# A change to a kernel

A Trainium2 kernel in Tile. Each change is traced through the code before it is run; then its result is given, and at the end why.

## The inputs

The reference program's inputs, by name, type and shape:

~~~text
x: float32 [16, 256, 320]
ctx_2048: float32 [16, 256, 512]
fside_S_0: float32 [256]
L0_xattn_Wq: float32 [320, 320]
L0_xattn_Wk: float32 [512, 320]
L0_xattn_Wv: float32 [512, 320]
L0_xattn_Wk_ip: float32 [512, 320]
L0_xattn_Wv_ip: float32 [512, 320]
L0_xattn_Wout: float32 [320, 320]
L0_xattn_bout: float32 [320]
L1_xattn_W_q: float32 [320, 320]
L1_xattn_W_k: float32 [512, 320]
L1_xattn_W_v: float32 [512, 320]
L1_xattn_W_k_ip: float32 [512, 320]
L1_xattn_W_v_ip: float32 [512, 320]
L1_xattn_W_out: float32 [320, 320]
L1_xattn_b_out: float32 [320]
~~~

## The kernel

This version passes the check below. Parts that the changes do not touch are left out, as marked.

~~~python
# ... lines 1 to 3 stand in the diff
from concourse import mybir
from concourse.masks import make_identity
from concourse._compat import with_exitstack
F32 = mybir.dt.float32
FR = mybir.dt.float32r
AF = mybir.ActivationFunctionType
ALU = mybir.AluOpType
AX = mybir.AxisListType
PSUM = bass.MemoryType.PSUM
DRAM = bass.MemoryType.DRAM
B = 16
S = 256
H = 20
HP = 24
D = 16
CP = 384
E = 512
T0 = 77
NIP = 4
T1 = S - NIP
DUP = S // 2 - NIP
SCALE = 0.25
EPS2 = 1e-24
NG = H // 4
KS0 = 127
KS1 = 100
XROW = 48
@with_exitstack
def xattn2(
# ... lines 33 to 46 left out
    wq1_d: bass.AP,
    wk1_d: bass.AP,
    wki1_d: bass.AP,
    wv1_d: bass.AP,
    wvi1_d: bass.AP,
    wo1_d: bass.AP,
    bo1_d: bass.AP,
    ind0_d: bass.AP,
# ... lines 55 to 60 stand in the diff
    f = lambda ap: ap.bitcast(F32)
    mm = nc.tensor.matmul
    def dma(out, in_):
        nc.sync.dma_start(*(f(ap) if ap.dtype == FR else ap for ap in (out, in_)))
    def after(late, early):
        tc.add_manual_dep(
            late.ins,
            early.ins.name,
            mybir.DependencyInfo(mybir.DependencyClass.NoSync, mybir.DependencyReason.DATA),
            reason="order in a bank",
        )
    const = ctx.enter_context(tc.tile_pool(name="const", bufs=1))
    dram = ctx.enter_context(tc.tile_pool(name="dram", bufs=1, space=DRAM))
    ps = ctx.enter_context(tc.tile_pool(name="ps", bufs=2, space=PSUM))
    BANKS = {"G": 1, "Y": 1}
    def bank(tag):
        return ps.tile([128, 512], F32, tag=tag, name=tag, bufs=BANKS.get(tag, 2))
    ident = const.tile([128, 128], F32, tag="ident", name="ident")
    make_identity(nc, ident)
    ident_r = const.tile([128, 128], FR, tag="ident_r", name="ident_r")
    nc.scalar.copy(ident_r, ident)
    mk = const.tile([128, 8], F32, tag="mk", name="mk")
    dma(mk, mk_d)
# ... lines 84 to 99 stand in the diff
        dma(raw, w_d.rearrange("(k p) n -> p k n", p=128))
# ... lines 101 to 106 stand in the diff
        first = last = None
        for i, (k, a, b) in enumerate(terms):
# ... lines 109 to 128 stand in the diff
            o = kp[:, m * 64 : (m + 1) * 64]
            a, z = prod(o, wki1, cip, 4, lambda t, s, k: t[:, s, k, m * 128 : (m + 1) * 128], lambda t, s, k: t[:, s, k, :])
            if prev is not None:
                after(a, prev)
            prev = z
# ... lines 134 to 155 stand in the diff
        rn = p1.tile([128, 64], F32, tag="rn", name="rn", bufs=1)
        nc.vector.tensor_copy(rn, rp[:, :64])
# ... lines 158 to 166 stand in the diff
            for t, c in ((0, 0), (1, 1), (4, 2)):
                nc.vector.tensor_scalar_add(vst[i][:, t, :, 16], vst[i][:, t, :, 16], tmask[:, c : c + 1])
            for t in (2, 3):
                nc.vector.memset(vst[i][:, t, :, 16], 1.0)
# ... lines 171 to 187 stand in the diff
                    for w, lo, hi, skip in parts:
                        n = hi - lo
                        kp = bank("ST"[m % 2])[:, : 2 * n]
                        prod(kp, w, ct, 4, lambda t, s, k: t[:, s, k, ms], lambda t, s, k: t[:, s, k, :, lo:hi])
                        ov = kp.rearrange("p (b t) -> p b t", b=2)[:, :, skip:]
                        o = slice(lo + skip, hi)
                        nc.scalar.copy(kst[0][:, m, :, o], ov)
                        nc.vector.tensor_sub(kst[1][:, m, :, o], ov, f(kst[0][:, m, :, o]))
                if l == 1:
                    for s in range(2):
                        nc.gpsimd.tensor_copy(
                            kst[s][:, :, :, T1:],
                            f(kip[:, s, :, 8 * c : 8 * (c + 1)]).rearrange("p m (b n) -> p m b n", b=2),
                        )
                for b in range(2):
                    for r, s in ((0, 0), (1, 0), (2, 1)):
                        dma(
                            kd[l][2 * c + b, r].rearrange("(m p) t -> p m t", p=128), kst[s][:, :, b, :]
                        )
# ... lines 207 to 212 stand in the diff
                    (2, wvi0, 128, 1.0),
                    (3, wv1, 0, 1.0),
                    (4, wv1, DUP, tmask[:, 2:3]),
                ):
                    vp = bank("GY"[t % 2])
                    prod(
                        vp[:, :320], ct, w, 4, lambda x, s, k: x[:, s, k, b, lo : lo + 128], lambda x, s, k: x[:, s, k, :]
                    )
# ... lines 221 to 230 left out
                ga, gb = gp
# ... lines 232 to 254 left out
                nc.vector.scalar_tensor_tensor(
                    G[:, 5, :], gb[:, 0:128], tmask[:, 2:3], f(G[:, 2, :]), op0=ALU.mult, op1=ALU.subtract
                )
                nc.vector.tensor_scalar_mul(G[:, 5, :], f(G[:, 5, :]), 2.0)
                nc.vector.scalar_tensor_tensor(
                    G[:, 6, 4:], gb[:, 128:T1], tmask[:, 2:3], f(G[:, 3, 4:]), op0=ALU.mult, op1=ALU.subtract
                )
                dma(gd[bb], G.rearrange("p g n -> p (g n)"))
    wp = ctx.enter_context(tc.tile_pool(name="wp", bufs=1))
# ... lines 264 to 273 stand in the diff
        nc.scalar.copy(ind1r, ind1)
        for i in range(NR):
            nc.gpsimd.memset(f(qs[1][i]), 0.0)
            nc.gpsimd.memset(f(ks[1][i]), 0.0)
            dma(ks[1][i][96:100], ind1r)
# ... lines 279 to 303 stand in the diff
            nc.scalar.copy(qh[:, 0, m], pp)
            nc.vector.tensor_sub(qh[:, 1, m], pp, f(qh[:, 0, m]))
        yield from project(wq[l], a, evac)
        qd = dram.tile([3, CP, S], F32, tag=f"qd{l}", name=f"qd{l}", bufs=2)
        for r, s in ((0, 0), (1, 1), (2, 0)):
            dma(qd[r].rearrange("(m p) t -> p m t", p=128), qh[:, s])
        return qh, qd
    def stack_rows(d):
        return d.rearrange("r (d h) t -> (r d) h t", h=HP)
    def load_x(b):
        x = w2.tile([128, 3, S], F32, tag="x", name="x")
# ... lines 315 to 332 stand in the diff
            tp = w2.tile([128, T0], F32, tag="tp", name="tp")
            zs = w2.tile([128, 1], F32, tag="zs", name="zs")
            nc.scalar.activation(tp, sp, AF.Exp, bias=mx, scale=SCALE, accum_out=zs)
            nc.vector.reciprocal(zs, zs)
            nc.vector.tensor_scalar_mul(tp, tp, zs)
            tps.append(tp)
            yield 1000
# ... lines 340 to 346 stand in the diff
        rs = w2.tile([128, 2, S], FR, tag="rs", name="rs")
        rp = bank("G").rearrange("p (t q) -> p t q", t=2)
        prev = None
        for t in range(2):
            a = mm(rp[:, t], mh[:, 0, t * 128 : (t + 1) * 128], tph[:, 1], start=True, stop=False)
            if prev is not None:
                after(a, prev)
# ... lines 354 to 361 stand in the diff
        dma(Q[0:XROW], stack_rows(qd)[:, hs])
        dma(K[0:XROW], stack_rows(kd[0][b])[:, hs])
        dma(Q[XROW : XROW + T0], tph[:, 0:1].to_broadcast([T0, 4, S]))
        dma(K[XROW:KS0], md[b, 0].unsqueeze(1).to_broadcast([79, 4, S]))
        mn = w2.tile([128, 2, 2, 4], FR, tag="mn0", name="mn0")
        for t in range(2):
            for p in range(2):
                sp = bank("S").rearrange("p (h t) -> p h t", h=2)
                for j in range(2):
                    mm(
                        sp[:, j],
                        Q[: XROW + T0, 2 * p + j, t * 128 : (t + 1) * 128],
                        K[: XROW + T0, 2 * p + j],
                        start=True,
                        stop=True,
                    )
                nc.vector.tensor_reduce(mn[:, t, 0, 2 * p : 2 * p + 2], sp[:, :, :T0], axis=AX.X, op=ALU.max)
                nc.vector.tensor_reduce(mn[:, t, 1, 2 * p : 2 * p + 2], sp[:, :, T0:], axis=AX.X, op=ALU.max)
                yield 230
        mp = bank("G")
        for t in range(2):
            mm(mp[:8, t * 128 : (t + 1) * 128], mn[:, t].rearrange("p a h -> p (a h)"), ident_r, start=True, stop=True)
        mt = w2.tile([8, S], FR, tag="mt0", name="mt0")
        nc.scalar.copy(mt, mp[:8, :S])
        mdr = dram.tile([2, 4, S], F32, tag="mdr", name="mdr", bufs=3)
        dma(mdr.rearrange("a h t -> (a h) t"), mt)
# ... lines 388 to 431 stand in the diff
        nc.vector.reciprocal(rz, nt[:, :, :, 16])
        nc.vector.tensor_mul(rz[:, 1], rz[:, 1], mk)
# ... lines 434 to 447 stand in the diff
            )
        yield from project(wo[l], hh, evac)
        return y
    def maxima1(b, g, qd):
        hs = slice(4 * g, 4 * g + 4)
        i = (b * NG + g) % NR
# ... lines 454 to 461 stand in the diff
                sp = bank("S").rearrange("p (h t) -> p h t", h=2)
                for j in range(2):
                    mm(
                        sp[:, j],
                        Q[:96, 2 * p + j, t * 128 : (t + 1) * 128],
                        K[:96, 2 * p + j],
                        start=True,
                        stop=True,
                    )
                nc.vector.tensor_reduce(mn[:, t, 2 * p : 2 * p + 2], sp[:, :, :T1], axis=AX.X, op=ALU.max)
                yield 230
        mp = bank("G")
        for t in range(2):
            mm(mp[:4, t * 128 : (t + 1) * 128], mn[:, t], ident_r, start=True, stop=True)
        mt = w2.tile([4, 1, S], FR, tag="mt1", name="mt1")
# ... lines 477 to 538 stand in the diff
        nc.scalar.activation(a, a, AF.Exp, scale=SCALE)
        z4 = small(1, "z4")
# ... lines 541 to 631 stand in the diff
    x, c = a["x"], a["ctx_2048"]
# ... lines 633 to 668 stand in the diff
    return [np.ascontiguousarray(o[k], dtype=np.float32) for k in _ORDER]
def kernel(**inputs):
    import numpy as _np
    import concourse.bacc as _bacc
    from concourse.bass_utils import run_bass_kernel_spmd as _run
    nc = _bacc.Bacc("TRN2", target_bir_lowering=False, num_devices=1)
    arrays, args = {}, []
    for name, a in zip(_ORDER, _layout(_np, inputs)):
        arrays[f"in_{name}_dram"] = a
        args.append(nc.dram_tensor(f"in_{name}_dram", a.shape, F32, kind="ExternalInput").ap())
    args.append(nc.dram_tensor("out_0_dram", (B, CP, S), F32, kind="ExternalOutput").ap())
# ... lines 680 to 684 left out
~~~

## The check

Each version is built for the chip and then run in the instruction-level simulator with its race detector on. The run must end, and the outputs must be finite and agree with the reference within bounds. A version can fail by a data race, a semaphore race, a deadlock, NaN or inf, wrong values, a read of memory that it has not written, or a refusal by the build. The simulator fills memory that was never written with NaN and refuses most reads of bytes that still belong to an earlier tile. Tile gives a tile its slot at its first write; tiles of one tag take their slots in the order in which the code first writes them, while other ready work may be reordered; a deadlock over slots is found when the kernel is built. The race detector takes semaphore waits and drains, with what follows from them, as order. Queue order serves between TensorE's matmuls and transposes, except in the row-tile case below; on another engine it does not order a compute instruction's write after an earlier compute instruction's read, whatever the distance. It also counts as data races, when nothing orders them, two engines on one PSUM bank and 32-partition quadrant, reads included; two matmuls from different row tiles of one tiling mode into one bank and quadrant; and two Pool instructions in which different Q7 cores both read or both write the same 16 partitions, the cores being counted from each operand's start partition. A wait on an engine's compute instruction covers its earlier compute instructions. Most reads of SBUF or PSUM bytes last written under another tensor's name are refused, padding included.

## Change 1, to the kernel above

~~~diff
--- before.py
+++ after.py
@@ -1,3 +1,4 @@
+import heapq
 from contextlib import ExitStack
 import concourse.bass as bass
 import concourse.tile as tile
@@ -55,6 +56,7 @@
     ind1_d: bass.AP,
     tmask_d: bass.AP,
     bmask_d: bass.AP,
+    kmask_d: bass.AP,
     out_d: bass.AP,
 ):
     nc = tc.nc
@@ -84,16 +86,16 @@
     bo = const.tile([128, 2, 3], F32, tag="bo", name="bo")
     dma(bo[:, 0, :], bo0_d)
     dma(bo[:, 1, :], bo1_d)
-    tmask = const.tile([128, 3], F32, tag="tmask", name="tmask")
+    tmask = const.tile([128, 7], F32, tag="tmask", name="tmask")
     dma(tmask, tmask_d)
-    bmask = const.tile([128, CP], F32, tag="bmask", name="bmask")
-    dma(bmask, bmask_d)
-    vip = const.tile([64, CP], F32, tag="vip", name="vip")
     kd = [dram.tile([B, 3, CP, S], F32, name=f"kd{l}") for l in range(2)]
     vd = dram.tile([B, 128, 5 * H * 32], F32, name="vd")
     gd = dram.tile([B, 128, 7 * 128], F32, name="gd")
+    bdd = dram.tile([B, 128, CP], F32, name="bdd")
+    kid = dram.tile([B, 128, 2 * CP], F32, name="kid")
+    x1d = dram.tile([B, CP, S], F32, name="x1d")
     md = dram.tile([B, 2, 79, S], F32, name="md")
-    def load_w(pool, w_d, n, tag, keep=None):
+    def load_w(pool, w_d, n, tag, keep=None, half=None):
         rows = w_d.shape[0]
         kt = rows // 128
         raw = pool.tile([128, 4, CP], F32, tag="wraw", name="wraw", bufs=2)[:, :kt, :n]
@@ -101,6 +103,8 @@
         hl = (keep or pool).tile([128, 2, kt, n], FR, tag=tag, name=tag, bufs=1)
         nc.scalar.copy(hl[:, 0], raw)
         nc.vector.tensor_sub(hl[:, 1], raw, f(hl[:, 0]))
+        if half is not None:
+            nc.vector.tensor_scalar_mul(hl[:, 1, 2], f(hl[:, 1, 2]), half)
         return hl
     def prod(out, lhs, rhs, kt, lsel, rsel):
         terms = [(k, a, b) for k in range(kt) for a, b in ((0, 0), (0, 1), (1, 0))]
@@ -109,20 +113,23 @@
             last = mm(out, lsel(lhs, a, k), rsel(rhs, b, k), start=i == 0, stop=i == len(terms) - 1)
             first = first or last
         return first, last
-    with tc.tile_pool(name="p1", bufs=2) as p1:
-        wk0 = load_w(p1, wk0_d, CP, "wk0")
-        wki0 = load_w(p1, wki0_d, CP, "wki0")
-        wk1 = load_w(p1, wk1_d, CP, "wk1")
-        wv0 = load_w(p1, wv0_d, 320, "wv0")
-        wvi0 = load_w(p1, wvi0_d, 320, "wvi0")
-        wv1 = load_w(p1, wv1_d, 320, "wv1")
-        cipT = p1.tile([128, 4, 64], F32, tag="cipT", name="cipT", bufs=1)
+    with ExitStack() as p1s:
+        p1 = p1s.enter_context(tc.tile_pool(name="p1", bufs=2))
+        p0s = tc.tile_pool(name="p0", bufs=1)
+        p0 = p0s.__enter__()
+        wk0 = load_w(p0, wk0_d, CP, "wk0", p1)
+        wki0 = load_w(p0, wki0_d, CP, "wki0", p1)
+        wk1 = load_w(p0, wk1_d, CP, "wk1", p1)
+        wv0 = load_w(p0, wv0_d, 320, "wv0", p1)
+        wvi0 = load_w(p0, wvi0_d, 320, "wvi0", p1)
+        wv1 = load_w(p0, wv1_d, 320, "wv1", p1)
+        cipT = p0.tile([128, 4, 64], F32, tag="cipT", name="cipT", bufs=1)
         dma(cipT, cipT_d.rearrange("(k p) n -> p k n", p=128))
         cip = p1.tile([128, 2, 4, 64], FR, tag="cip", name="cip", bufs=1)
         nc.scalar.copy(cip[:, 0], cipT)
         nc.vector.tensor_sub(cip[:, 1], cipT, f(cip[:, 0]))
         kip = p1.tile([128, 2, 3, 64], FR, tag="kip", name="kip", bufs=1)
-        wki1 = load_w(p1, wki1_d, CP, "wtmp")
+        wki1 = load_w(p0, wki1_d, CP, "wtmp")
         kp = bank("G")
         prev = None
         for m in range(3):
@@ -134,22 +141,27 @@
         kpv = kp[:, :192].rearrange("p (m n) -> p m n", n=64)
         nc.scalar.copy(kip[:, 0], kpv)
         nc.vector.tensor_sub(kip[:, 1], kpv, f(kip[:, 0]))
-        wvi1 = load_w(p1, wvi1_d, CP, "wtmp")
+        wvi1 = load_w(p0, wvi1_d, CP, "wtmp")
         vp = bank("G")
         prod(vp[:64, :CP], cip, wvi1, 4, lambda t, s, k: t[:, s, k, :], lambda t, s, k: t[:, s, k, :])
+        vip = p1.tile([64, CP], F32, tag="vip", name="vip", bufs=1)
         nc.vector.tensor_copy(vip, vp[:64, :CP])
-        cipn = p1.tile([64, E], F32, tag="cipn", name="cipn", bufs=1)
+        bmask = p1.tile([128, CP], F32, tag="bmask", name="bmask", bufs=1)
+        dma(bmask, bmask_d)
+        kmask = p1.tile([128, 3, 32], F32, tag="kmask", name="kmask", bufs=1)
+        dma(kmask, kmask_d.rearrange("(m p) c -> p m c", p=128))
+        cipn = p0.tile([64, E], F32, tag="cipn", name="cipn", bufs=1)
         dma(cipn, cip_d)
-        sq = p1.tile([64, E], F32, tag="sq", name="sq", bufs=1)
+        sq = p0.tile([64, E], F32, tag="sq", name="sq", bufs=1)
         nc.vector.tensor_mul(sq, cipn, cipn)
-        nrm = p1.tile([64, 1], F32, tag="nrm", name="nrm", bufs=1)
+        nrm = p0.tile([64, 1], F32, tag="nrm", name="nrm", bufs=1)
         nc.vector.tensor_reduce(nrm, sq, axis=AX.X, op=ALU.add)
         nc.scalar.activation(nrm, nrm, AF.Sqrt)
         nc.vector.tensor_scalar_max(nrm, nrm, 1e-12)
         nc.vector.reciprocal(nrm, nrm)
-        dg = p1.tile([64, 64], F32, tag="dg", name="dg", bufs=1)
+        dg = p0.tile([64, 64], F32, tag="dg", name="dg", bufs=1)
         nc.vector.tensor_scalar_mul(dg, ident[:64, :64], nrm)
-        ones = p1.tile([64, 128], F32, tag="ones", name="ones", bufs=1)
+        ones = p0.tile([64, 128], F32, tag="ones", name="ones", bufs=1)
         nc.vector.memset(ones, 1.0)
         rp = bank("G")
         mm(rp[:, :64], ones, dg, start=True, stop=True)
@@ -158,9 +170,9 @@
         vst = [p1.tile([128, 5, H, 32], F32, tag=f"vst{i}", name=f"vst{i}", bufs=1) for i in range(2)]
         gst = [p1.tile([128, 7, 128], FR, tag=f"gst{i}", name=f"gst{i}", bufs=1) for i in range(2)]
         mst = [p1.tile([79, 2, S], FR, tag=f"mst{i}", name=f"mst{i}", bufs=1) for i in range(2)]
-        ind0 = p1.tile([2, S], F32, tag="ind0", name="ind0", bufs=1)
+        ind0 = p0.tile([2, S], F32, tag="ind0", name="ind0", bufs=1)
         dma(ind0, ind0_d)
-        ind0r = p1.tile([2, S], FR, tag="ind0r", name="ind0r", bufs=1)
+        ind0r = p0.tile([2, S], FR, tag="ind0r", name="ind0r", bufs=1)
         nc.scalar.copy(ind0r, ind0)
         for i in range(2):
             nc.gpsimd.memset(vst[i], 0.0)
@@ -171,17 +183,19 @@
             nc.gpsimd.memset(f(gst[i]), 0.0)
             nc.gpsimd.memset(f(mst[i]), 0.0)
             dma(mst[i][77:79, 0, :], ind0r)
+        p0s.__exit__(None, None, None)
+        pl = p1s.enter_context(tc.tile_pool(name="pl", bufs=2))
         for c in range(B // 2):
-            craw = p1.tile([128, 4, 2 * S], F32, tag="craw", name="craw", bufs=1)
+            craw = pl.tile([128, 4, 2 * S], F32, tag="craw", name="craw", bufs=1)
             dma(
                 craw, cT_d[:, 2 * c * S : 2 * (c + 1) * S].rearrange("(k p) n -> p k n", p=128)
             )
-            ct = p1.tile([128, 2, 4, 2, S], FR, tag="ct", name="ct")
+            ct = pl.tile([128, 2, 4, 2, S], FR, tag="ct", name="ct")
             flat = ct.rearrange("p s k b t -> p s k (b t)")
             nc.scalar.copy(flat[:, 0], craw)
             nc.vector.tensor_sub(flat[:, 1], craw, f(flat[:, 0]))
             for l in range(2):
-                kst = [p1.tile([128, 3, 2, S], FR, tag=f"kst{s}", name=f"kst{s}") for s in range(2)]
+                kst = [pl.tile([128, 3, 2, S], FR, tag=f"kst{s}", name=f"kst{s}") for s in range(2)]
                 for m in range(3):
                     ms = slice(m * 128, (m + 1) * 128)
                     parts = ((wk0, 0, 78, 0), (wki0, 76, S, 1)) if l == 0 else ((wk1, 0, T1, 0),)
@@ -207,6 +221,21 @@
             for b in range(2):
                 bb = 2 * c + b
                 V, G, M = vst[b], gst[b], mst[b]
+                kb = pl.tile([128, 2, 3, 32, NIP], FR, tag="kb", name="kb", bufs=1)
+                for s in range(2):
+                    nc.vector.tensor_mul(
+                        kb[:, s],
+                        f(kip[:, s, :, 4 * bb : 4 * bb + 4]).unsqueeze(2).to_broadcast([128, 3, 32, NIP]),
+                        kmask.unsqueeze(3).to_broadcast([128, 3, 32, NIP]),
+                    )
+                dma(kid[bb], kb.rearrange("p s m c n -> p (s m c n)"))
+                sel = pl.tile([64, 32, NIP], F32, tag="sel", name="sel", bufs=1)
+                nc.gpsimd.tensor_copy(sel, ident[:64, 4 * bb : 4 * bb + 4].unsqueeze(1).to_broadcast([64, 32, NIP]))
+                bp = bank("G")
+                mm(bp[:, :CP], sel.rearrange("p a n -> p (a n)"), vip, start=True, stop=True)
+                bd = pl.tile([128, CP], F32, tag="bd", name="bd", bufs=1)
+                nc.vector.tensor_mul(bd, bp[:, :CP], bmask)
+                dma(bdd[bb], bd)
                 for t, w, lo, sc in (
                     (0, wv0, 0, tmask[:, 0:1]),
                     (1, wvi0, 0, tmask[:, 1:2]),
@@ -264,10 +293,9 @@
     NR = 2
     qs = [[wp.tile([128, 4, S], FR, tag=f"qs{l}{i}", name=f"qs{l}{i}") for i in range(NR)] for l in range(2)]
     ks = [[wp.tile([128, 4, S], FR, tag=f"ks{l}{i}", name=f"ks{l}{i}") for i in range(NR)] for l in range(2)]
-    kip = [wp.tile([48, 4, 32], F32, tag=f"kip{i}", name=f"kip{i}") for i in range(2)]
     with tc.tile_pool(name="p2", bufs=1) as p2:
-        wq = [load_w(p2, w, CP, f"wq{l}", wp) for l, w in enumerate((wq0_d, wq1_d))]
-        wo = [load_w(p2, w, CP, f"wo{l}", wp) for l, w in enumerate((wo0_d, wo1_d))]
+        wq = [load_w(p2, w, CP, f"wq{l}", wp, tmask[:, 3:4]) for l, w in enumerate((wq0_d, wq1_d))]
+        wo = [load_w(p2, w, CP, f"wo{l}", wp, tmask[:, 4:5]) for l, w in enumerate((wo0_d, wo1_d))]
         ind1 = p2.tile([4, 4, S], F32, tag="ind1", name="ind1")
         dma(ind1, ind1_d)
         ind1r = p2.tile([4, 4, S], FR, tag="ind1r", name="ind1r")
@@ -279,25 +307,26 @@
     zone = wp.tile([128, 32], F32, tag="zone", name="zone")
     nc.vector.memset(zone, 0.0)
     nc.vector.memset(zone[:, 21:22], 4.0)
-    for i in range(2):
-        nc.gpsimd.memset(kip[i], 0.0)
-    pip = [wp.tile([128, 8, 32], F32, tag=f"pip{i}", name=f"pip{i}") for i in range(2)]
+    pip = [wp.tile([128, 8, 32], F32, tag="pip", name="pip")]
     hsn = [wp.tile([128, 3, 8, 2, 16], F32, tag=f"hsn{i}", name=f"hsn{i}") for i in range(2)]
-    for i in range(2):
-        nc.gpsimd.memset(pip[i], 0.0)
-        nc.gpsimd.memset(hsn[i], 0.0)
+    nc.gpsimd.memset(pip[0], 0.0)
     w2 = ctx.enter_context(tc.tile_pool(name="w2", bufs=2))
-    def split(src, name, eng):
-        hl = w2.tile([128, 2, 3, S], FR, tag="hl", name=name)
-        nc.scalar.copy(hl[:, 0], src)
-        eng.tensor_sub(hl[:, 1], src, f(hl[:, 0]))
+    def split(src, neg, eng):
+        hl = w2.tile([128, 5, S], FR, tag="hl", name="hl")
+        nc.scalar.copy(hl[:, 0:3], src)
+        eng.tensor_sub(hl[:, 3:5], src[:, 0:2], f(hl[:, 0:2]))
+        nc.vector.scalar_tensor_tensor(
+            hl[:, 2], f(hl[:, 2]), neg, src[:, 2], op0=ALU.mult, op1=ALU.add
+        )
         return hl
     def project(w, a, evac):
+        terms = [(s, k, t) for k in range(2) for s, t in ((0, k), (0, 3 + k), (1, k))] + [(0, 2, 2), (1, 2, 2)]
         for m in range(3):
             pp = bank("G")[:, :S]
-            prod(pp, w, a, 3, lambda t, s, k: t[:, s, k, m * 128 : (m + 1) * 128], lambda t, s, k: t[:, s, k, :])
+            for i, (s, k, t) in enumerate(terms):
+                mm(pp, w[:, s, k, m * 128 : (m + 1) * 128], a[:, t], start=i == 0, stop=i == len(terms) - 1)
             evac(m, pp)
-            yield 1000
+            yield 900
     def queries(l, a):
         qh = w2.tile([128, 2, 3, S], FR, tag="q", name="q", bufs=1)
         def evac(m, pp):
@@ -315,18 +344,24 @@
         dma(x, xT_d[b].rearrange("(k p) t -> p k t", p=128))
         return x
     def before0(b, x):
-        xs = split(x, "xs", nc.gpsimd)
+        xs = split(x, tmask[:, 5:6], nc.gpsimd)
         qh, qd = yield from queries(0, xs)
-        kt = w2.tile([128, 2, 3, T0 + 1], FR, tag="kt", name="kt", bufs=1)
+        kt = w2.tile([128, 3, 2, T0 + 1], FR, tag="kt", name="kt", bufs=1)
         for s, r in ((0, 0), (1, 2)):
-            dma(kt[:, s], kd[0][b, r].rearrange("(m p) t -> p m t", p=128)[:, :, : T0 + 1])
+            dma(kt[:, :, s], kd[0][b, r].rearrange("(m p) t -> p m t", p=128)[:, :, : T0 + 1])
         mh = w2.tile([T0, 2, S], FR, tag="mh", name="mh", bufs=1)
         dma(mh, md[b].rearrange("s p t -> p s t")[:T0])
         tps = []
         for t in range(2):
             sf = bank("G")
-            sp = sf[:, :T0]
-            prod(sf[:, : T0 + 1], qh, kt, 3, lambda x_, s, k: x_[:, s, k, t * 128 : (t + 1) * 128], lambda x_, s, k: x_[:, s, k, :])
+            N = T0 + 1
+            for k in range(3):
+                qt = lambda h: qh[:, h, k, t * 128 : (t + 1) * 128]
+                mm(sf[:, : 2 * N], qt(0), kt[:, k].rearrange("p s n -> p (s n)"), start=k == 0, stop=False)
+                mm(sf[:, :N], qt(1), kt[:, k, 0], start=False, stop=k == 2)
+            sp = w2.tile([128, T0], F32, tag="sp", name="sp")
+            nc.scalar.copy(sp, sf[:, N : N + T0])
+            nc.vector.tensor_add(sp, sp, sf[:, :T0])
             mx = w2.tile([128, 1], F32, tag="mx", name="mx")
             nc.vector.tensor_reduce(mx, sp, axis=AX.X, op=ALU.max)
             nc.vector.tensor_scalar_mul(mx, mx, -SCALE)
@@ -340,7 +375,7 @@
         tpp = bank("G")
         for t in range(2):
             nc.tensor.transpose(tpp[:T0, t * 128 : (t + 1) * 128], tps[t], ident)
-        tph = w2.tile([T0, 2, S], FR, tag="tph", name="tph")
+        tph = w2.tile([T0, 2, S], FR, tag="tph", name="tph", bufs=1)
         nc.scalar.copy(tph[:, 0], tpp[:T0, :S])
         nc.vector.tensor_sub(tph[:, 1], tpp[:T0, :S], f(tph[:, 0]))
         yield 500
@@ -354,8 +389,8 @@
             prev = mm(rp[:, t], mh[:, 1, t * 128 : (t + 1) * 128], tph[:, 0], start=False, stop=True)
         nc.scalar.copy(rs, rp)
         yield 500
-        return x, qd, tph, rs
-    def maxima0(b, g, qd, tph):
+        return qd, tph, rs
+    def maxima0(b, g, qd, tph, _):
         hs = slice(4 * g, 4 * g + 4)
         i = (b * NG + g) % NR
         Q, K = qs[0][i], ks[0][i]
@@ -388,44 +423,58 @@
         dma(Q[XROW + T0 : KS0], mdr)
         yield 200
         return Q, K
-    def heads0(b, g, Q, K, rs, v, hn):
-        P = [w2.tile([128, 2, 2, S], F32, tag="P0", name="P0", bufs=3) for _ in range(2)]
-        for p in range(2):
+    def heads0(b):
+        rs, hn = get("o0", b)[2], hsn[0]
+        P = {}
+        pv = None
+        for i in range(2 * NG + 1):
+            g, p = divmod(i, 2)
+            if g < NG:
+                Q, K = get("m0", b, g)
+                P[i] = w2.tile([128, 2, 2, S], F32, tag="P0", name="P0", bufs=3)
             for t in range(2):
-                st = bank("T").rearrange("p (h t) -> p h t", h=2)
-                mm(st, ident_r, rs[:, t : t + 1].to_broadcast([128, 2, S]), start=True, stop=False)
-                two = [
-                    mm(
-                        st[:, j],
-                        K[:KS0, 2 * p + j, t * 128 : (t + 1) * 128],
-                        Q[:KS0, 2 * p + j],
-                        start=False,
-                        stop=j == 1,
-                    )
-                    for j in range(2)
-                ]
-                after(two[1], two[0])
-                nc.scalar.activation(P[p][:, t], st, AF.Exp, scale=SCALE)
-                yield 450
-        pv = bank("P")
-        prev = None
-        for vt, t, o in ((0, 0, 0), (1, 0, S), (2, 1, S)):
-            this = []
-            for s in range(4):
-                this.append(
-                    mm(
-                        pv[32 * s : 32 * s + 32, o : o + S],
-                        v[:, vt, 4 * g + s],
-                        P[s // 2][:, t, s % 2],
-                        start=vt < 2,
-                        stop=vt != 1,
-                    )
-                )
-            if vt == 1:
-                for s in range(4):
-                    after(this[s], prev[s])
-            prev = this
-            yield 500
+                if g < NG:
+                    st = bank("T").rearrange("p (h t) -> p h t", h=2)
+                    mm(st, ident_r, rs[:, t : t + 1].to_broadcast([128, 2, S]), start=True, stop=False)
+                    two = [
+                        mm(
+                            st[:, j],
+                            K[:KS0, 2 * p + j, t * 128 : (t + 1) * 128],
+                            Q[:KS0, 2 * p + j],
+                            start=False,
+                            stop=j == 1,
+                        )
+                        for j in range(2)
+                    ]
+                    after(two[1], two[0])
+                    nc.scalar.activation(P[i][:, t], st, AF.Exp, scale=SCALE)
+                    yield 450
+                if p == 0 and g > 0:
+                    if t == 0:
+                        pv = bank("P")
+                        first = values0(b, g - 1, pv, get("v0", b), P, 0)
+                        yield 500
+                    else:
+                        second = values0(b, g - 1, pv, get("v0", b), P, 1)
+                        for s in range(4):
+                            after(second[s], first[s])
+                        yield 500
+                        values0(b, g - 1, pv, get("v0", b), P, 2)
+                        yield 500
+                        settle0(g - 1, pv, hn)
+    def values0(b, g, pv, v, P, vt):
+        t, o = ((0, 0), (0, S), (1, S))[vt]
+        return [
+            mm(
+                pv[32 * s : 32 * s + 32, o : o + S],
+                v[:, vt, 4 * g + s],
+                P[2 * g + s // 2][:, t, s % 2],
+                start=vt < 2,
+                stop=vt != 1,
+            )
+            for s in range(4)
+        ]
+    def settle0(g, pv, hn):
         nt = w2.tile([128, 2, 8, 32], F32, tag="nt0", name="nt0")
         nc.vector.transpose(nt.rearrange("p a f c -> p (a f c)"), pv)
         rz = w2.tile([128, 2, 8], F32, tag="rz0", name="rz0")
@@ -434,14 +483,16 @@
         tmp = w2.tile([128, 2, 8, 16], F32, tag="tmp", name="tmp")
         nc.vector.tensor_mul(tmp, nt[:, :, :, 0:16], rz.unsqueeze(3).to_broadcast([128, 2, 8, 16]))
         nc.gpsimd.tensor_add(hn[:, g // 2, :, g % 2], tmp[:, 0], tmp[:, 1])
-    def finish(l, hn, resid, extra):
+        if g == NG - 1:
+            nc.gpsimd.tensor_copy(hn[:, 2, :, 1], hn[:, 2, :, 0])
+    def finish(l, hn, resid, extra=None):
         hT = w2.tile([128, 3, S], F32, tag="hT", name="hT", bufs=1)
         for p in range(3):
             nc.vector.transpose(hT[:, p], hn[:, p].rearrange("p f r d -> p (f r d)"))
         if extra is not None:
             yield from extra(hT)
-        hh = split(hT, "hh", nc.vector)
-        y = resid if l else w2.tile([128, 3, S], F32, tag="y", name="y")
+        hh = split(hT, tmask[:, 6:7], nc.vector)
+        y = resid
         def evac(m, pp):
             nc.vector.scalar_tensor_tensor(
                 y[:, m], pp, bo[:, l, m : m + 1], resid[:, m], op0=ALU.add, op1=ALU.add
@@ -454,8 +505,6 @@
         Q, K = qs[1][i], ks[1][i]
         dma(Q[0:XROW], stack_rows(qd)[:, hs])
         dma(K[0:XROW], stack_rows(kd[1][b])[:, hs])
-        ki = kip[i]
-        nc.gpsimd.tensor_copy(ki[:, :, 22:26], f(K[0:XROW, :, T1:S]))
         mn = w2.tile([128, 2, 4], FR, tag="mn1", name="mn1")
         for t in range(2):
             for p in range(2):
@@ -477,62 +526,82 @@
         nc.scalar.copy(mt[:, 0], mp[:4, :S])
         dma(Q[96:KS1], mt.to_broadcast([4, 4, S]))
         yield 200
-        return Q, K, ki
-    def heads1(b, g, Q, K, ki, v, gm, nt):
-        P = [w2.tile([128, 2, 2, S], F32, tag="P1", name="P1", bufs=3) for _ in range(2)]
-        wt = [w2.tile([128, 2, 2, S], F32, tag="wt", name="wt", bufs=3) for _ in range(2)]
-        phs = []
-        for p in range(2):
-            for t, lo in ((0, 0), (1, DUP)):
-                st = bank("T").rearrange("p (h t) -> p h t", h=2)
-                for j in range(2):
-                    mm(st[:, j], K[:KS1, 2 * p + j, lo : lo + 128], Q[:KS1, 2 * p + j], start=True, stop=True)
-                nc.scalar.activation(P[p][:, t], st, AF.Exp, scale=SCALE)
-                yield 230
-            ph = w2.tile([128, 2, 2, S], FR, tag="ph", name="ph")
-            nc.scalar.activation(ph, P[p], AF.Copy, scale=0.5)
-            nc.gpsimd.tensor_sub(wt[p], P[p], f(ph))
-            phs.append(ph)
-        pv = bank("P")
-        for n in range(3):
-            for s in range(4):
-                o = pv[32 * s : 32 * s + 32, :S]
-                if n == 0:
-                    mm(o, ki[:, s], f(Q[:XROW, s]), start=True, stop=False)
-                else:
-                    mm(o, v[:, n - 1, 4 * g + s], P[s // 2][:, n - 1, s % 2], start=False, stop=False)
-            yield 500
-        for p in range(2):
-            for t, blocks in ((0, ((0, 0), (2, 1), (4, 0), (5, 1))), (1, ((1, 0), (3, 1), (6, 1)))):
-                yp = bank("Y").rearrange("p (h t) -> p h t", h=2)
-                for n, (gb, kt) in enumerate(blocks):
-                    mm(yp, gm[:, gb], phs[p][:, kt], start=n == 0, stop=n == len(blocks) - 1)
-                nc.vector.tensor_mul(wt[p][:, t], yp, wt[p][:, t])
-                yield 800
-            nc.gpsimd.tensor_add(wt[p][:, 0], wt[p][:, 0], wt[p][:, 1])
+        return Q, K
+    def heads1(b):
+        (gm, nt), hn = get("g1", b), hsn[1]
+        P, W, R = {}, {}, {}
+        blocks = (((0, 0), (2, 1), (4, 0), (5, 1)), ((1, 0), (3, 1), (6, 1)))
+        pv = None
+        for i in range(2 * NG + 2):
+            g, p = divmod(i, 2)
+            if g < NG:
+                Q, K = get("m1", b, g)
+                P[i] = w2.tile([128, 2, 2, S], F32, tag="P1", name="P1", bufs=4)
+            for t in range(2):
+                if g < NG:
+                    st = bank("T").rearrange("p (h t) -> p h t", h=2)
+                    lo = (0, DUP)[t]
+                    for j in range(2):
+                        mm(st[:, j], K[:KS1, 2 * p + j, lo : lo + 128], Q[:KS1, 2 * p + j], start=True, stop=True)
+                    nc.scalar.activation(P[i][:, t], st, AF.Exp, scale=SCALE)
+                    yield 230
+                if 0 <= i - 1 < 2 * NG:
+                    yp = bank("Y").rearrange("p (h t) -> p h t", h=2)
+                    for n, (gb, kt) in enumerate(blocks[t]):
+                        mm(yp, gm[:, gb], R[i - 1][:, kt], start=n == 0, stop=n == len(blocks[t]) - 1)
+                    nc.vector.tensor_mul(W[i - 1][:, t], yp, W[i - 1][:, t])
+                    yield 800
+                if t == 0 and pv is not None:
+                    pv = settle1(i // 2 - 1 - (i % 2 == 0), pv, W, nt, hn)
+                    yield 500
+            if g < NG:
+                R[i] = w2.tile([128, 2, 2, S], FR, tag="ph", name="ph")
+                W[i] = w2.tile([128, 2, 2, S], F32, tag="wt", name="wt", bufs=3)
+                nc.scalar.activation(R[i], P[i], AF.Copy, scale=0.5)
+                nc.gpsimd.tensor_sub(W[i], P[i], f(R[i]))
+            if 0 <= i - 1 < 2 * NG:
+                nc.gpsimd.tensor_add(W[i - 1][:, 0], W[i - 1][:, 0], W[i - 1][:, 1])
+            if i >= 2 and i % 2 == 0:
+                pv, v = bank("P"), get("v1", b)
+                for n in range(2):
+                    for s in range(4):
+                        h = 4 * (g - 1) + s
+                        mm(pv[32 * s : 32 * s + 32, :S], v[:, n, h], P[h // 2][:, n, h % 2], start=n == 0, stop=False)
+                    yield 500
+    def settle1(g, pv, W, nt, hn):
         for s in range(4):
-            mm(pv[32 * s : 32 * s + 32, :S], zone, wt[s // 2][:, 0, s % 2], start=False, stop=True)
-        nc.vector.transpose(nt[:, g].rearrange("p f c -> p (f c)"), pv[:, :S])
-        yield 500
-    def after1(b, nt, x):
+            h = 4 * g + s
+            mm(pv[32 * s : 32 * s + 32, :S], zone, W[h // 2][:, 0, h % 2], start=False, stop=True)
+        na = w2.tile([128, 8, 32], F32, tag="na", name="na")
+        nc.vector.transpose(na.rearrange("p f c -> p (f c)"), pv[:, :S])
+        nc.gpsimd.tensor_copy(nt[:, g], na[:, :, 16:22])
+        rz = w2.tile([128, 8], F32, tag="rz1", name="rz1")
+        nc.vector.reciprocal(rz, na[:, :, 16])
+        nc.vector.tensor_mul(
+            hn[:, g // 2, :, g % 2], na[:, :, 0:16], rz.unsqueeze(2).to_broadcast([128, 8, 16])
+        )
+        if g == NG - 1:
+            nc.gpsimd.tensor_copy(hn[:, 2, :, 1], hn[:, 2, :, 0])
+        return None
+    def close1(b, nt, si):
+        get("h1", b)
         small = lambda n, t: w2.tile([128, NG, 8] + ([n] if n > 1 else []), F32, tag=t, name=t, bufs=1)
-        rz = small(1, "rz1")
-        nc.vector.reciprocal(rz, nt[:, :, :, 16])
         u = small(1, "u")
-        nc.vector.tensor_mul(u, nt[:, :, :, 16], nt[:, :, :, 16])
-        nc.vector.scalar_tensor_tensor(u, u, EPS2, nt[:, :, :, 21], op0=ALU.mult, op1=ALU.max)
+        nc.vector.tensor_mul(u, nt[:, :, :, 0], nt[:, :, :, 0])
+        nc.vector.scalar_tensor_tensor(u, u, EPS2, nt[:, :, :, 5], op0=ALU.mult, op1=ALU.max)
         r = small(1, "r")
         nc.scalar.activation(r, u, AF.Ln)
         nc.scalar.activation(r, r, AF.Exp, scale=-0.5)
         w = small(1, "w")
         nc.vector.tensor_mul(w, r, r)
         nc.vector.tensor_mul(w, w, u)
-        nc.vector.tensor_scalar(w, w, -0.5, 1.5, op0=ALU.mult, op1=ALU.add)
+        nc.vector.tensor_scalar(w, w, -1.0, 3.0, op0=ALU.mult, op1=ALU.add)
         nc.vector.tensor_mul(r, r, w)
         b4 = lambda t: t.unsqueeze(3).to_broadcast([128, NG, 8, NIP])
         a = small(NIP, "a")
-        nc.vector.tensor_mul(a, nt[:, :, :, 17:21], b4(r))
-        nc.vector.scalar_tensor_tensor(a, a, 2.0, nt[:, :, :, 22:26], op0=ALU.mult, op1=ALU.add)
+        nc.vector.tensor_mul(a, nt[:, :, :, 1:5], b4(r))
+        by_group = lambda t: t[:, :, : NG * NIP].rearrange("p f (g n) -> p g f n", n=NIP)
+        nc.vector.tensor_add(a, a, by_group(si))
         m4 = small(1, "m4")
         nc.vector.tensor_reduce(m4, a, axis=AX.X, op=ALU.max)
         nc.vector.tensor_sub(a, a, b4(m4))
@@ -541,91 +610,101 @@
         nc.vector.tensor_reduce(z4, a, axis=AX.X, op=ALU.add)
         nc.vector.reciprocal(z4, z4)
         nc.vector.tensor_mul(z4, z4, mk.unsqueeze(1).to_broadcast([128, NG, 8]))
-        pi = pip[b % 2]
-        nc.vector.tensor_mul(
-            pi[:, :, : NG * NIP].rearrange("p f (g n) -> p g f n", n=NIP), a, b4(z4)
-        )
+        pi = pip[0]
+        nc.vector.tensor_mul(by_group(pi), a, b4(z4))
         pT = w2.tile([128, S], F32, tag="pT", name="pT", bufs=1)
         nc.vector.transpose(pT, pi.rearrange("p f c -> p (f c)"))
-        bp = bank("G")
-        sel = w2.tile([64, 32, NIP], F32, tag="sel", name="sel", bufs=1)
-        nc.gpsimd.tensor_copy(sel, ident[:64, 4 * b : 4 * b + 4].unsqueeze(1).to_broadcast([64, 32, NIP]))
-        mm(bp[:, :CP], sel.rearrange("p a n -> p (a n)"), vip, start=True, stop=True)
         bd = w2.tile([128, CP], F32, tag="bd", name="bd", bufs=1)
-        nc.vector.tensor_mul(bd, bp[:, :CP], bmask)
-        yield 700
+        dma(bd, bdd[b])
+        yield 10
         hn = hsn[1]
-        for par, n in ((0, 3), (1, 2)):
-            nc.vector.tensor_mul(
-                hn[:, :n, :, par],
-                nt[:, par::2, :, 0:16],
-                rz[:, par::2].unsqueeze(3).to_broadcast([128, n, 8, 16]),
-            )
         def extra(hT):
             for p in range(3):
                 ip = bank("G")[:, :S]
                 mm(ip, bd[:, p * 128 : (p + 1) * 128], pT, start=True, stop=True)
                 nc.vector.tensor_add(hT[:, p], hT[:, p], ip)
                 yield 430
+        x = w2.tile([128, 3, S], F32, tag="x", name="x")
+        dma(x, x1d[b].rearrange("(k p) t -> p k t", p=128))
         y = yield from finish(1, hn, x, extra)
         dma(out_d[b].rearrange("(k p) t -> p k t", p=128), y)
-    ready = {}
-    def first():
-        pre = yield from before0(0, load_x(0))
-        for b in range(B):
-            x, qd, tph, rs = pre
-            if b + 1 < B:
-                xn = load_x(b + 1)
-            v = w2.tile([128, 3, H, 32], F32, tag="v0", name="v0", bufs=1)
-            dma(v, vd[b].rearrange("p (t h e) -> p t h e", t=5, h=H)[:, 0:3])
-            hn = hsn[0]
-            nxt = yield from maxima0(b, 0, qd, tph)
-            for g in range(NG):
-                cur = nxt
-                if g + 1 < NG:
-                    nxt = yield from maxima0(b, g + 1, qd, tph)
-                yield from heads0(b, g, *cur, rs, v, hn)
-                if g == 2 and b + 1 < B:
-                    pre = yield from before0(b + 1, xn)
-            x1 = yield from finish(0, hn, x, None)
-            xs = split(x1, "xs1", nc.gpsimd)
-            _, qd1 = yield from queries(1, xs)
-            ready[b] = x1, qd1
-            yield None
-    def second():
-        for b in range(B):
-            x, qd = ready.pop(b)
-            v = w2.tile([128, 2, H, 32], F32, tag="v1", name="v1", bufs=1)
-            dma(v, vd[b].rearrange("p (t h e) -> p t h e", t=5, h=H)[:, 3:5])
-            gm = w2.tile([128, 7, 128], FR, tag="gm", name="gm", bufs=1)
-            dma(gm, gd[b].rearrange("p (g n) -> p g n", n=128))
-            nt = w2.tile([128, NG, 8, 32], F32, tag="nt1", name="nt1", bufs=1)
-            nxt = yield from maxima1(b, 0, qd)
-            for g in range(NG):
-                cur = nxt
-                if g + 1 < NG:
-                    nxt = yield from maxima1(b, g + 1, qd)
-                yield from heads1(b, g, *cur, v, gm, nt)
-            yield from after1(b, nt, x)
-            yield None
-    LEAD = 1.35
-    streams = [[first(), 0.0, 34000.0, 0.0], [second(), LEAD, 41000.0, LEAD]]
-    while streams:
-        st = min(streams, key=lambda t: t[1])
+    def open0(b):
+        return (yield from before0(b, load_x(b)))
+    def load_v0(b):
+        v = w2.tile([128, 3, H, 32], F32, tag="v0", name="v0", bufs=1)
+        dma(v, vd[b].rearrange("p (t h e) -> p t h e", t=5, h=H)[:, 0:3])
+        return v
+        yield
+    def close0(b):
+        get("h0", b)
+        x1 = yield from finish(0, hsn[0], load_x(b))
+        dma(x1d[b].rearrange("(k p) t -> p k t", p=128), x1)
+        xs = split(x1, tmask[:, 5:6], nc.gpsimd)
+        qh, qd = yield from queries(1, xs)
+        kb = w2.tile([128, 2, 3, 128], FR, tag="kb", name="kb", bufs=1)
+        dma(kb, kid[b].rearrange("p (s m c) -> p s m c", s=2, m=3))
+        sp = bank("G")[:, :S]
+        prod(sp, kb, qh, 3, lambda t, s, k: t[:, s, k], lambda t, s, k: t[:, s, k])
+        si = w2.tile([128, 8, 32], F32, tag="si", name="si", bufs=3)
+        nc.vector.transpose(si.rearrange("p f c -> p (f c)"), sp)
+        yield 1000
+        return qd, si
+    def load_g(b):
+        gm = w2.tile([128, 7, 128], FR, tag="gm", name="gm")
+        dma(gm, gd[b].rearrange("p (g n) -> p g n", n=128))
+        nt = w2.tile([128, NG, 8, 6], F32, tag="nt1", name="nt1")
+        return gm, nt
+        yield
+    def load_v1(b):
+        v = w2.tile([128, 2, H, 32], F32, tag="v1", name="v1", bufs=1)
+        dma(v, vd[b].rearrange("p (t h e) -> p t h e", t=5, h=H)[:, 3:5])
+        return v
+        yield
+    results, tasks, waiting = {}, {}, []
+    def task(key, start, end, cost, make):
+        tasks[key] = make
+        waiting.append((start, len(waiting), (end - start) / cost, key))
+    def step(key):
+        make = tasks[key]
+        if callable(make):
+            tasks[key] = make = make()
         try:
-            cost = next(st[0])
-            if cost is None:
-                st[3] += 1
-                st[1] = st[3]
-            else:
-                st[1] = min(st[1] + cost / st[2], st[3] + 1)
-        except StopIteration:
-            streams.remove(st)
+            return next(make)
+        except StopIteration as e:
+            results[key] = e.value
+            return None
+    def get(*key):
+        while key not in results:
+            step(key)
+        return results[key]
+    L1 = 1.65
+    for b in range(B):
+        t = b + L1
+        task(("o0", b), b - 0.65, b - 0.2, 6000, lambda b=b: open0(b))
+        task(("v0", b), b + 0.07, b + 1, 1, lambda b=b: load_v0(b))
+        task(("g1", b), t - 0.05, t, 1, lambda b=b: load_g(b))
+        task(("v1", b), t + 0.12, t + 1, 1, lambda b=b: load_v1(b))
+        for g in range(NG):
+            u = 0.2 * g
+            task(("m0", b, g), b + u - 0.27, b + u - 0.08, 1150, lambda b=b, g=g: maxima0(b, g, *get("o0", b)))
+            task(("m1", b, g), t + u - 0.27, t + u - 0.08, 1150, lambda b=b, g=g: maxima1(b, g, get("c0", b)[0]))
+        task(("h0", b), b, b + 1.06, 16500, lambda b=b: heads0(b))
+        task(("h1", b), t, t + 1.1, 26000, lambda b=b: heads1(b))
+        task(("c0", b), b + 1.07, b + 1.35, 6100, lambda b=b: close0(b))
+        task(("c1", b), t + 1.11, t + 1.5, 5100, lambda b=b: close1(b, get("g1", b)[1], get("c0", b)[1]))
+    heapq.heapify(waiting)
+    while waiting:
+        at, n, rate, key = heapq.heappop(waiting)
+        if key in results:
+            continue
+        cost = step(key)
+        if cost is not None:
+            heapq.heappush(waiting, (at + cost * rate, n, rate, key))
 _ORDER = [
     "xT", "cT", "cip", "cipT", "mk",
     "wq0", "wk0", "wki0", "wv0", "wvi0", "wo0", "bo0",
     "wq1", "wk1", "wki1", "wv1", "wvi1", "wo1", "bo1",
-    "ind0", "ind1", "tmask", "bmask",
+    "ind0", "ind1", "tmask", "bmask", "kmask",
 ]
 def _layout(np, inputs):
     a = {k: np.asarray(v) for k, v in inputs.items()}
@@ -633,36 +712,42 @@
     def cols_dh(w):
         w = w.reshape(w.shape[0], H, D).transpose(0, 2, 1)
         return np.pad(w, ((0, 0), (0, 0), (0, HP - H))).reshape(w.shape[0], CP)
-    def rows(w):
-        return np.pad(w, ((0, CP - w.shape[0]), (0, 0)))
+    def twice(w, axis):
+        return np.concatenate([w, np.take(w, range(256, 320), axis)], axis)
     def by_slot(w):
-        w = np.pad(w.reshape(NG, 4, D, -1), ((0, 1), (0, 0), (0, 0), (0, 0)))
+        w = w.reshape(NG, 4, D, -1)
+        w = np.concatenate([w, w[-1:]])
         return w.reshape(3, 2, 4, D, -1).transpose(0, 2, 1, 3, 4).reshape(CP, -1)
     def bias(v):
-        return np.pad(v, (0, CP - v.shape[0])).reshape(3, 128).T
+        return twice(v, 0).reshape(3, 128).T
     p = np.arange(128)
     t = np.arange(S)
     o = {
-        "xT": np.pad(x.transpose(0, 2, 1), ((0, 0), (0, CP - 320), (0, 0))),
+        "xT": twice(x.transpose(0, 2, 1), 1),
         "cT": c.transpose(2, 0, 1).reshape(E, B * S),
         "cip": c[:, T1:].reshape(B * NIP, E),
         "cipT": c[:, T1:].reshape(B * NIP, E).T,
         "mk": np.tile(a["fside_S_0"].reshape(8, 32).T, (4, 1)),
     }
     for l, n in enumerate(("L0_xattn_W", "L1_xattn_W_")):
-        o[f"wq{l}"] = rows(cols_dh(a[n + "q"]))
+        o[f"wq{l}"] = twice(cols_dh(a[n + "q"]), 0)
         o[f"wk{l}"] = cols_dh(a[n + "k"])
         o[f"wv{l}"] = a[n + "v"]
         o[f"wki{l}"] = cols_dh(a[n + "k_ip"])
         o[f"wvi{l}"] = a[n + "v_ip"]
-        o[f"wo{l}"] = np.pad(by_slot(a[n + "out"]), ((0, 0), (0, CP - 320)))
+        o[f"wo{l}"] = twice(by_slot(a[n + "out"]), 1)
         o[f"bo{l}"] = bias(a["L0_xattn_bout" if l == 0 else "L1_xattn_b_out"])
     o["wvi1"] = by_slot(a["L1_xattn_W_v_ip"].T).T
     o["ind0"] = -np.stack([t < T0, t >= T0]).astype(np.float32)
     o["ind1"] = -np.repeat(np.eye(4, dtype=np.float32)[:, :, None], S, axis=2)
-    o["tmask"] = np.stack([p < T0, p >= T0, p >= NIP], axis=1).astype(np.float32)
+    even = p % 32 < 16
+    o["tmask"] = np.stack(
+        [p < T0, p >= T0, p >= NIP, p < 64, even, -1.0 * (p >= 64), -1.0 * ~even], axis=1
+    ).astype(np.float32)
+    h, slot, g = np.arange(CP)[:, None] % HP, np.arange(32)[None] // 8, np.arange(32)[None] % 8
+    o["kmask"] = (h == 4 * g + slot).astype(np.float32)
     r = np.arange(CP)
-    group = 2 * (r // 128) + (r % 32) // 16
+    group = np.minimum(2 * (r // 128) + (r % 32) // 16, NG - 1)
     o["bmask"] = (
         (p[:, None] // 32 == (r % 128)[None] // 32) & ((p[:, None] % 32) // 4 == group[None])
     ).astype(np.float32)
~~~

### Trace

1. The hunks in order.
- `kmask_d` argument; `tmask` widened to 7 columns. `bmask` and `vip` leave `const`. DRAM `bdd`, `kid` and `x1d` are added.
- `load_w` takes `half`, which scales `hl[:, 1, 2]`.
- Setup is split into pools `p1`, `p0` (closed before the loop) and `pl`.
- The setup loop gains `kb`, `sel`, one bank G matmul and `bd`, stored to `kid` and `bdd`.
- `kip` and the `hsn` memsets go; `pip` becomes one tile. `split` makes 5 planes and `project` 8 terms.
- `before0`: `kt` reordered, `tph` one buffer, `sp` copied out of the bank.
- `heads0`/`heads1` become per-batch pipelines with `settle0`/`settle1`. `after1` becomes `close1`. P1 gets 4 buffers, `gm` and `nt1` 2.
- Two streams become a heap of tasks with `get`.
- `_layout` repeats rows 256–319 instead of padding.

2. New arithmetic. `twice` makes rows 320–383 copies of 256–319. In `split`, plane 2 becomes `hl*neg + src`: for p < 64 `neg` is 0 and the high part remains, for p >= 64 it is -1 and the low part remains. `project` uses (0,2,2) and (1,2,2), and `half` zeroes the low weight on p >= 64. That gives hi·hi + hi·lo + lo·hi. For `wo`, `by_slot` repeats group 4 as group 5 and the masks follow `p % 32 < 16`. The arithmetic closes.

3. Is `hsn` read unwritten now that its memset is gone? Groups 0–4 write `hn[:, g // 2, :, g % 2]`; the missing [2, 1] comes from `nc.gpsimd.tensor_copy(hn[:, 2, :, 1], hn[:, 2, :, 0])` at `g == NG - 1`. Closed. `pip[0]` keeps its memset. `si` is the transpose of a bank area written whole.

4. Pools and space. `p0` opens after `p1` and closes before `pl` opens, so nesting holds. In the main phase P1 adds 4096 bytes and `gm` 3584, while dropping tag `y` saves 6144, `nt1` 3200, `hl` 2048, `tph` 2048 and `const` 3072. New `kb` and `si` take 3072 each and `na` 2048. The total does not grow materially.

5. Banks. G 1, Y 1, S, T, P 2 each: 8. Each G and T use ends before a yield. P is held over yields by one `heads0` and one `heads1`, two in all. In `before0` the narrower matmul overlaps the wider one, so they stay in TensorE order, and both column ranges are started by `k == 0`.

6. P0 slots. At i=2g, P[2g-2], P[2g-1] and P[2g] are live: three slots. P[2g+1] comes after `values0(..., 2)`. Across batches, P'[1] is first written at 900·1.06/16500 = 0.058 into the next batch, after the last `values0` at 16000·1.06/16500 = 1.028. Closed.

7. W and P1 across batches. W'[1] and P'[2] are first written at 2520·1.1/26000 = 0.107 into the next batch, but `values` and `settle1` of the old group 4 are forced by `get("h1", b)` at 1.11. The new writes wait for instructions emitted later. Those need P[8], P[9], W[8], W[9], `v1` and a P bank, none of which depends on the waiting writes, so other work can be reordered past them. No cycle found.

8. The shared `qs`/`ks`. They are persistent tiles indexed by `i = (b * NG + g) % NR` with `NR = 2`, so Tile orders accesses as the code emits them. `get("m0", b, g)` ensures a group is written before use, but nothing makes the next user of the slot wait until the old group's matmuls have been emitted; only times do. Do the times suffice in layer 0?

9. `h0` runs at 1.06/16500 per unit of cost. i=0 and i=1 have segments at 0, 450, 900, 1350. For i=2: 1800, 2250, 2750, 3200, 3700; i=3 at 4200 and 4650. The period is 3300 per group. Last read of g=1: 4650, time 0.299; `m0` g=3 starts at 0.33. g=2: 7950, 0.511 against 0.53. g=3: 11250, 0.723 against 0.73 (next batch's g=0). g=4: 14550, 0.9347 against next batch's g=1 at 1 + 0.2 - 0.27 = 0.93.

10. The last comparison fails. Slots agree: 5b+4 and 5(b+1)+1 = 5b+6 have the same parity. At b+0.93 the first `next` of `maxima0(b+1, 1)` emits `dma(Q[0:XROW], ...)` and `dma(K[0:XROW], ...)` before its first yield. At b+0.9347 `heads0(b)` emits i=9, t=1: `K[:KS0, 2 * p + j, ...]` times `Q[:KS0, 2 * p + j]`. Program order is write then read, so Tile makes this matmul read the next batch's group 1.

11. Can `get` pull `h0` ahead? Only `get("h0", b)` in `close0`, at b+1.07. It cannot.

12. Layer 1, rate 1.1/26000. Costs: i=0 460; i=1 2060; even i from 2 to 8: 2060+1000; odd i from 3 to 9: 2060+500. Starts: i=3 5580, i=5 11200, i=7 16820, i=9 22440. The t=1 segment of an odd i is 1530 later (230+800+500).
- g=1 last read 7110, 0.301, against `m1` g=3 at 0.33: holds.
- g=2 last read 12730, 0.539, against `m1` g=4 at 0.53: overwritten first.
- g=3 last read 18350, 0.776, against next g=0 at 0.73: overwritten first.
- g=4, both segments of i=9 at 0.949 and 1.014, against next g=1 at 0.93: overwritten first.

The g=2 case lies within one batch, so even the last batch is hit. Only `get("h1", b)` at 1.11 could advance `h1`.

13. What the wrong reads give. The buffers hold finite queries and keys of another group, with a maximum row still of the old group, since the new row is written only after all `mn` segments. Exponents are mismatched but ordinarily finite. No race follows, because Tile puts semaphores on the emitted order, and no unwritten byte is read.

14. Weighing. Setup, masks, slots and banks close. The emission order of steps 10 and 12 is fixed Python arithmetic, hence certain on every schedule: several heads use another group's queries and keys in part of their attention. The forecast is finite but wrong outputs; overflow from the mismatched maxima is a lesser possibility.

Verdict before the run: it gives wrong values (chance of passing: 6 in 100).

### Result

The version produced NaN or inf.

~~~text
NonfiniteError: dt.float32@T_15035_set:[[512, 128], [1, 512]]_acted has 14 nonfinite elements, 0.0213623046875%
~~~

## Trying a fix

Steps 10 and 12 found this fault. The message fits their mismatched exponents, step 14's lesser possibility: 14 of 128 × 512 scattered `acted` values, likely one `bank("T")` through `AF.Exp`, overflow. The repair must start each `m0` and `m1` task after its slot's last read.

~~~diff
--- before.py
+++ after.py
@@ -687,6 +687,6 @@
         for g in range(NG):
             u = 0.2 * g
-            task(("m0", b, g), b + u - 0.27, b + u - 0.08, 1150, lambda b=b, g=g: maxima0(b, g, *get("o0", b)))
-            task(("m1", b, g), t + u - 0.27, t + u - 0.08, 1150, lambda b=b, g=g: maxima1(b, g, get("c0", b)[0]))
+            task(("m0", b, g), b + u - 0.18, b + u - 0.08, 1150, lambda b=b, g=g: maxima0(b, g, *get("o0", b)))
+            task(("m1", b, g), t + u - 0.18, t + u - 0.08, 1150, lambda b=b, g=g: maxima1(b, g, get("c0", b)[0]))
         task(("h0", b), b, b + 1.06, 16500, lambda b=b: heads0(b))
         task(("h1", b), t, t + 1.1, 26000, lambda b=b: heads1(b))
~~~

Reuses now start at 0.22, 0.42, 0.62, 0.82 and 1.02. Last reads are 0.087, 0.299, 0.511, 0.723, 0.935 in layer 0 and 0.063, 0.301, 0.539, 0.776, 1.014 in layer 1, so each precedes. Where `heads0` or `heads1` arrives first, `get` completes the group after those reads. No space is added. `tph` is still read at 0.62, before its successor at 0.70. A second fault, hidden by the overflow, is the main risk. Chance of passing: 80 in 100.

The patched version passed the check.

The pass bears out the clocked reuse of `qs` and `ks`, not which layer overflowed; the patched version was not run on a chip. "scattered" was a guess: only a count is given. This cures the fault but gives up 0.09 of each maxima task's lead. Layer 1's margin is 1.02 against 1.014, and no line enforces it. `hsn` is likewise reused by clock alone, 1.27 against 1.07 in layer 0.

## Why change 1 failed

Tile keeps the order in which the code emits accesses to a persistent tile, so a reuse of a slot is right only if the old contents' last read is emitted first. Before the change, `heads0(b, g, ...)` was fully emitted before `maxima0(b, g + 2, ...)`, across batches too, and likewise in layer 1. The heap left that to its start times. A chip would compute the same mixed scores, so it is harmed (not run).

The trace in hindsight. Steps 8 to 12 hold on the deciding order. Step 13 went wrong: "Exponents are mismatched but ordinarily finite" was assumed, not tested, although the same step had noted that the row still holds the old group's maximum. `nc.scalar.activation(P[i][:, t], st, AF.Exp, scale=SCALE)` is sure not to overflow only while the matching maximum keeps `st` at most about zero. With another group's maximum the argument has no such bound, and one query whose old maximum lies far below its new scores is enough. The inputs are not printed, so the code does not make the overflow certain; but both outcomes arise from the same read, and an overflow is reported before wrong values are compared, so it should have had equal weight at least. Step 14 ranked overflow as "a lesser possibility" on no printed ground.

To carry over. When a sequential emission order becomes a timed one, compare the first write to each rotating persistent buffer with the last read of its old contents, across batches too. If a softmax then gets another group's maximum, the bound on the argument of `Exp` is gone: depending on the data the result is overflow or merely wrong values, so forecast both.
